# A change to a kernel

A Trainium2 kernel in raw Bass. Each change is traced through the code before it is run; then its result is given, and at the end why.

## The inputs

The reference program's inputs, by name, type and shape:

~~~text
x: float32 [6250, 64]
src: int32 [100000]
dst: int32 [100000]
edge_attr_32: float32 [100000, 32]
edge_type_2: int32 [100000]
L0_gnn_relation_emb: float32 [2, 64]
L0_gnn_att_w: float32 [128, 1]
L0_gnn_att_b: float32 [1]
L0_gnn_W_w: float32 [64, 64]
L0_gnn_W_b: float32 [64]
L1_gnn_ew1: float32 [160, 64]
L1_gnn_eb1: float32 [64]
L1_gnn_ew2: float32 [64, 64]
L1_gnn_eb2: float32 [64]
L1_gnn_nw1: float32 [128, 64]
L1_gnn_nb1: float32 [64]
L1_gnn_nw2: float32 [64, 64]
L1_gnn_nb2: float32 [64]
~~~

## The kernel

This version passes the check below. Parts that the changes do not touch are left out, as marked.

~~~python
import concourse.bass as bass
from concourse import mybir
from contextlib import ExitStack
f32 = mybir.dt.float32
i32 = mybir.dt.int32
bf16 = mybir.dt.bfloat16
ALU = mybir.AluOpType
ACT = mybir.ActivationFunctionType
AX = mybir.AxisListType
N = 6250
E = 100000
D = 64
A = 32
P = 128
HI = -(-N // P)
TG = 16
GE = TG * P
EG = -(-E // GE)
EJ = EG * TG
TAIL = (E - (EG - 1) * GE) // TG
WIN = 2 * P
NB = HI + 1
B2 = 3 * NB // 4
ST = 832
SG = ST // TG
SS = ST + TG
FULL = E // P
R = D + A + 4
KEY, DST, TYP0, TYP1 = range(D + A, R)
TT = 7
C7 = 7
NC = HI // C7
W = D + 1
SLOTS = TG
L1B = 7
RANK_STEPS = 8
SPLIT_STEPS = 4
EPS = 1e-05
# ... lines 39 to 41 left out
def bass_gnn_two_layers(nc, x, src, dst, attr, etype, rel, att_w, att_b, WT, W_b,
                        ew1, eb1, ew2, eb2, nw1, nb1, nw2, nb2, out):
    sorted_rec = nc.dram_tensor("sorted_rec", (P * SS, R), f32, kind="Internal").ap()
    q_table = nc.dram_tensor("q_table", (HI * P, D), f32, kind="Internal").ap()
    tile_dram = nc.dram_tensor("tile_dram", (2, TT * P), i32, kind="Internal").ap()
# ... lines 47 to 49 left out
    with ctx:
        def sb(name, shape, dt=f32):
            return ctx.enter_context(nc.sbuf_tensor(name, shape, dt))
        def sem(name):
            return ctx.enter_context(nc.semaphore(name))
        def sems(name, n):
            return [sem(f"{name}{k}") for k in range(n)]
        def merged(ap):
            return ap.rearrange("p a b -> p (a b)")
# ... lines 59 to 75 left out
        count = sb("count", [P, NB])
# ... lines 77 to 83 left out
        before = sb("before", [P, NB])
# ... lines 85 to 110 left out
        ident = sb("ident", [P, P])
        ident_h = sb("ident_h", [P, P], bf16)
        hot_all = sb("hot_all", [P, 2, TG * P])
        hot = [hot_all[:, s, :].rearrange("p (t e) -> p t e", e=P) for s in range(2)]
        win_hot = [hot_all[:, s, :].bitcast(bf16).rearrange("p (w e) -> p w e", w=2) for s in range(2)]
        both = [sb(f"both{s}", [P, TG, 2 * D]) for s in range(2)]
        zeros = sb("zeros", [P, 512], bf16)
        zero_rec = sb("zero_rec", [P, 1, R])
        acc0 = sb("acc0", [P, HI + SLOTS, 2 * D])
        junk_dve, junk_act, hi_h = (merged(acc0[:, 8 * n:8 * n + 4, :]).bitcast(bf16)[:, 0:EJ] for n in range(3))
        xs = sb("xs", [P, HI, D])
        att = sb("att", [P, 2, HI])
# ... lines 123 to 128 left out
        W65 = sb("W65", [W, D])
        Eab = sb("Eab", [W, 2 * D])
        ec_blk = sb("ec_blk", [P, 4, D])
        ew2_65 = sb("ew2_65", [W, D])
        na65 = sb("na65", [W, D])
        nb64 = sb("nb64", [D, D])
        nw2_65 = sb("nw2_65", [W, D])
        eps = sb("eps", [P, 1])
        x1 = sb("x1", [P, HI, W])
        x1T = early[0:W, :]
        ptab = sb("ptab", [P, HI, D])
        acc1 = sb("acc1", [P, HI + 3 * L1B, W])
        aggr = [sb(f"aggr{s}", [P, C7, W]) for s in range(2)]
        part = [hot_all[:, 0, r * C7 * D:(r + 1) * C7 * D].rearrange("p (h d) -> p h d", d=D) for r in range(2)]
        tmp, th = (merged(both[s][:, 0:4, :])[:, 0:C7 * D].rearrange("p (h d) -> p h d", d=D) for s in range(2))
        mean = sb("mean", [P, C7])
        var = sb("var", [P, HI])
        dev = sb("dev", [P, HI])
        rstd = sb("rstd", [P, HI])
        srec1 = [merged(rec[s][:, :, :])[:, 0:TG * (A + 4)].rearrange("p (t r) -> p t r", r=A + 4) for s in range(2)]
        qrow = [merged(both[s][:, 0:8, :]).rearrange("p (t d) -> p t d", d=D) for s in range(2)]
        pre = [merged(both[s][:, 8:16, :]).rearrange("p (t d) -> p t d", d=D) for s in range(2)]
        attrT = [acc0[:, 8 * s:8 * s + 4, :] for s in range(2)]
        hrow = [merged(acc0[:, 16 + 10 * s:16 + 10 * s + 9, :])[:, 0:TG * W].rearrange("p (t w) -> p t w", w=W) for s in range(2)]
        hotT = acc0[:, 36:52, :]
        q_out = merged(acc0[:, 40:65, :])[:, 0:HI * D].rearrange("p (h d) -> p h d", d=D)
        agT = hot_all[0:D, 0, 0:C7 * P]
        hidT = hot_all[0:W, 0, P * 8:P * 8 + C7 * P]
        hT = hot_all[0:W, 1, 0:C7 * P]
        nT = hT
        psum = ctx.enter_context(nc.psum_tensor("psum", [P, 8, 512], f32))
        banks = psum[:, :, :].rearrange("p b n -> p (b n)")
        win_T = [banks[:, 1024 * s:1024 * (s + 1)].bitcast(bf16) for s in range(2)]
        CW = C7 * P
        pair = lambda b: banks[:, 512 * b:512 * b + CW]
# ... lines 164 to 194 left out
        agg_step = sem("agg_step")
        n_agg = sem("n_agg")
        n_T1 = sem("n_T1")
        n_T1c = sem("n_T1c")
        n_lin = sem("n_lin")
        n_th = sem("n_th")
        n_step = sem("n_step")
        n_dev = sem("n_dev")
        n_x1 = sem("n_x1")
        n_T2 = sem("n_T2")
        n_T2c = sem("n_T2c")
        n_pq = sem("n_pq")
        n_p = sem("n_p")
        n_q = sem("n_q")
# ... lines 209 to 229 left out
        f_hidc = sem("f_hidc")
        f_out = sem("f_out")
        f_step = sem("f_step")
        f_dev = sem("f_dev")
        f_ready = sem("f_ready")
        stored = sem("stored")
        at = {}
        block = ctx.enter_context(nc.Block())
        def zero_last_tiles(eng, start, stop, done):
            eng.wait_ge(prep, at["ends"])
            eng.wait_ge(tail_zeroed, 16)
            ends = [eng.alloc_register(f"end{k}") for k in range(C7)]
            with eng.Fori(start, stop) as i:
                eng.load(ends, ends_i[0:1, bass.ts(i, C7)])
                for k in range(C7):
                    end = eng.snap(ends[k], min_val=0, max_val=ST - 1)
                    eng.dma_start(by_tile[:, bass.ds(end, 1), :], zero_rec[:, :, :]).then_inc(done, 16)
        @block.vector
        def _(dve):
            def chain(semaphore, start=0):
                n = [0]
                def step(ins):
                    n[0] += 1
                    ins.then_inc(semaphore, 1)
                    dve.wait_ge(semaphore, start + n[0])
                return step, n
# ... lines 256 to 310 left out
                def rstep(ins):
                    m[0] += 1
                    ins.then_inc(rank_step, 1)
                    dve.wait_ge(rank_step, g * RANK_STEPS + m[0])
# ... lines 315 to 328 left out
            def window_matrices(g, s, n_slot):
                dve.wait_ge(dstT_done, g + 1)
                if n_slot is not None:
                    dve.wait_ge(x_rows_done, g - 1)
                for w in range(2):
                    ins = dve.tensor_scalar(win_hot[s][:, w, :], win_T[s], iota_w[:, w:w + 1], None, ALU.is_equal)
                ins.then_inc(win_hot_ready, 1)
            def split_window(g, s, n_slot):
                m = [0]
                def sstep(ins):
                    m[0] += 1
                    ins.then_inc(split_step, 1)
                    dve.wait_ge(split_step, g * SPLIT_STEPS + m[0])
# ... lines 342 to 348 left out
            def indices(g, s, n_slot):
                if n_slot is not None:
                    dve.wait_ge(x_gathered[s], 16 * TG * n_slot)
                dve.tensor_copy(gidx[s][:, :], meta[:, bass.ts(g, TG), 1]).then_inc(xidx_ready, 1)
            def places(fast):
                def group(g, s, n_slot):
                    if fast:
                        window_matrices(g, s, n_slot)
                        split_window(g, s, n_slot)
                    else:
                        indices(g, s, n_slot)
                    rank(g, s, n_slot)
# ... lines 361 to 391 left out
            at["att"] = n[0]
            dve.memset(acc0[:, :, :], 0.0).then_inc(added0, 1)
            for s in range(2):
                dve.memset(aggr[s][:, :, D:W], 1.0)
# ... lines 396 to 398 left out
            def hot_matrix(s, key):
                return dve.tensor_tensor(hot[s][:, :, :], iota_bc, key.unsqueeze(2).to_broadcast([P, TG, P]), ALU.is_equal)
            def edges0(g, s, n_slot, first):
                dve.wait_ge(srec0_in[s], 16 * n_slot)
                if not first:
                    dve.wait_ge(sums0, g - 1)
                hot_matrix(s, rec[s][:, :, KEY]).then_inc(hot0_ready, 1)
            def add0(g, s):
                h0 = dve.value_load(tile_hi[0:1, bass.ds(g * TG, 1)], min_val=0, max_val=HI - 1)
                dve.wait_ge(sums0, g + 1)
                dve.wait_ge(added0, g + 1)
                view = merged(acc0[:, :, :])[:, bass.ds(h0 * (2 * D), SLOTS * 2 * D)]
                dve.tensor_tensor(view, banks[:, 2048 * s:2048 * s + SLOTS * 2 * D], view, ALU.add).then_inc(added0, 1)
            dve.wait_ge(table_in, 32)
            for s in range(2):
# ... lines 414 to 417 left out
                    add0(2 * i + s - 2, s)
            for s in range(2):
                add0(SG - 2 + s, s)
            def centre(rstep, rows, target, hs):
                rstep(dve.tensor_reduce(mean[:, :], rows, AX.X, ALU.add))
                rstep(dve.tensor_scalar(mean[:, :], mean[:, :], 1.0 / D, None, ALU.mult))
                rstep(dve.tensor_tensor(target, rows, mean[:, :].unsqueeze(2).to_broadcast([P, C7, D]), ALU.subtract))
                rstep(dve.tensor_tensor(tmp[:, :, :], target, target, ALU.mult))
                rstep(dve.tensor_reduce(var[:, hs], tmp[:, :, :], AX.X, ALU.add))
            step, n = chain(n_step)
            chunks = [slice(c * C7, (c + 1) * C7) for c in range(NC)]
            for c, hs in enumerate(chunks):
                dve.wait_ge(n_th, c + 1)
                step(dve.tensor_tensor(th[:, :, :], th[:, :, :], xs[:, hs, :], ALU.add))
                centre(step, th[:, :, :], x1[:, hs, 0:D], hs)
                at["th", c] = n[0] - 2
            at["var"] = n[0]
            dve.wait_ge(n_dev, 1)
            step(dve.reciprocal(rstd[:, :], dev[:, :]))
            for c in range(NC + 1):
                if c < NC:
                    hs = chunks[c]
                    dve.tensor_tensor(x1[:, hs, 0:D], x1[:, hs, 0:D], rstd[:, hs].unsqueeze(2).to_broadcast([P, C7, D]), ALU.mult).then_inc(n_x1, 1)
                if c >= 1:
                    dve.wait_ge(n_p, c)
                    dve.tensor_copy(q_out[:, chunks[c - 1], :], pair(4 + 2 * ((c - 1) % 2)).rearrange("p (h w) -> p h w", w=2 * D)[:, :, D:2 * D]).then_inc(n_q, 1)
            def edges1(g, s, n_slot, first):
                dve.wait_ge(srec1_in[s], 16 * n_slot)
                if not first:
                    dve.wait_ge(rows1_in[s], 16 * TG * (n_slot - 1))
                dve.tensor_copy(gidx[s][:, :], srec1[s][:, :, DST - D]).then_inc(idx1_ready, 1)
                if not first:
                    dve.wait_ge(sums1, g - 1)
                hot_matrix(s, srec1[s][:, :, KEY - D]).then_inc(hot1_ready, 1)
            def add_q(g, s, n_slot, first):
                dve.wait_ge(rows1_in[s], 16 * TG * n_slot)
                for q in range(4):
                    dve.wait_ge(pre_done, 4 * g + q + 1)
                    if not first:
                        dve.wait_ge(h_ready, 4 * g + q - 7)
                    dve.tensor_tensor(pre[s][:, 4 * q:4 * q + 4, :],
                                      psum[:, 6 + q % 2, 0:4 * D].rearrange("p (t d) -> p t d", d=D),
                                      qrow[s][:, 4 * q:4 * q + 4, :], ALU.add).then_inc(pre_added, 1)
            def add1(g):
                h0 = dve.value_load(tile_hi[0:1, bass.ds(g * TG, 1)], min_val=0, max_val=HI - 1)
                dve.wait_ge(sums1, g + 1)
                dve.wait_ge(added1, g + 1)
                view = merged(acc1[:, :, :])[:, bass.ds(h0 * W, 3 * L1B * W)].rearrange("p (b n) -> p b n", b=3)
                dve.tensor_tensor(view, psum[:, 0:3, 0:L1B * W], view, ALU.add).then_inc(added1, 1)
            for s in range(2):
                edges1(s, s, 1, True)
# ... lines 469 to 478 left out
                add_q(SG - 2 + s, s, SG // 2, False)
                add1(SG - 2 + s)
            step, n = chain(f_step)
            for c, hs in enumerate(chunks):
                dve.wait_ge(f_out, c + 1)
                step(dve.tensor_tensor(th[:, :, :], psum[:, 6 + c % 2, 0:C7 * D].rearrange("p (h d) -> p h d", d=D), x1[:, hs, 0:D], ALU.add))
                at["out", c] = n[0]
                centre(step, th[:, :, :], xs[:, hs, :], hs)
            at["var1"] = n[0]
            dve.wait_ge(f_dev, 1)
            step(dve.reciprocal(rstd[:, :], dev[:, :]))
            for hs in chunks:
                dve.tensor_tensor(xs[:, hs, :], xs[:, hs, :], rstd[:, hs].unsqueeze(2).to_broadcast([P, C7, D]), ALU.mult).then_inc(f_ready, 1)
        @block.sync
        def _(sp):
            sp.wait_ge(memset_done, 3)
            for a, t, done in ((src, src_i, src_loaded), (dst, dst_i, loaded), (etype, typ_i, loaded)):
                full = a[0:(EG - 1) * GE].rearrange("(g p k) -> p g k", p=P, k=TG)
                sp.dma_start(t[:, 0:EG - 1, :], full).then_inc(done, 16)
                sp.dma_start(t[0:TAIL, EG - 1, :], a[(EG - 1) * GE:E].rearrange("(p k) -> p k", k=TG)).then_inc(done, 16)
            sp.wait_ge(memset_done, 15)
            sp.wait_ge(src_loaded, 32)
            last = (HI - 1) * P
            sp.dma_start(xs[:, 0:HI - 1, :], x[0:last, :].rearrange("(h p) d -> p h d", p=P)).then_inc(node_in, 16)
            sp.dma_start(xs[0:N - last, HI - 1, :], x[last:N, :]).then_inc(node_in, 16)
            sp.dma_start(attw_b[:, :, :], att_w.rearrange("(h d) o -> o h d", h=2).to_broadcast([P, 2, D])).then_inc(node_in, 16)
            sp.dma_start(attb_b[:, :], att_b.unsqueeze(0).to_broadcast([P, 1])).then_inc(node_in, 16)
            sp.dma_start(rel_b[:, :, :], rel.unsqueeze(0).to_broadcast([P, 2, D])).then_inc(node_in, 16)
            for w, b, t in ((WT, W_b, W65[:, :]), (ew1[0:D, :], eb1, Eab[:, 0:D]), (ew2, eb2, ew2_65[:, :]),
                            (nw1[0:D, :], nb1, na65[:, :]), (nw2, nb2, nw2_65[:, :])):
                sp.dma_start(t[0:D, :], w).then_inc(node_in, 16)
                sp.dma_start(t[D:W, :], b.unsqueeze(0)).then_inc(node_in, 16)
            sp.dma_start(Eab[0:D, D:2 * D], ew1[D:2 * D, :]).then_inc(node_in, 16)
            sp.dma_start(nb64[:, :], nw1[D:2 * D, :]).then_inc(node_in, 16)
            for q in range(4):
                sp.dma_start(ec_blk[A * q:A * (q + 1), q, :], ew1[2 * D:2 * D + A, :]).then_inc(node_in, 16)
            attr_v = attr.rearrange("e a -> (e a)")
            def load_attr(g, s):
                sp.dma_start(merged(attr_in[s][:, :, :]),
                             attr_v[bass.ts(g, GE * A)].rearrange("(p n) -> p n", p=P)).then_inc(attr_loaded[s], 16)
            def load_window(g, s):
                first = sp.value_load(win_i[0:1, bass.ds(g, 1)], min_val=0, max_val=N - WIN)
                sp.dma_start(xwin[s][:, :, :], x[bass.ds(first, WIN), :].rearrange("(w p) d -> p w d", p=P)).then_inc(xwin_in[s], 16)
# ... lines 522 to 555 left out
            def load_sorted0(g, s):
                sp.dma_start(merged(rec[s][:, :, :]), by_lane[:, bass.ts(g, TG * R)]).then_inc(srec0_in[s], 16)
            def load_sorted1(g, s):
                sp.dma_start(srec1[s], by_tile[:, bass.ts(g, TG), D:R]).then_inc(srec1_in[s], 16)
# ... lines 560 to 570 left out
            for c in range(NC):
                sp.wait_ge(n_q, c + 1)
                sp.dma_start(q_table.rearrange("(h p) d -> p h d", p=P)[:, c * C7:(c + 1) * C7, :],
                             q_out[:, c * C7:(c + 1) * C7, :]).then_inc(q_stored, 16)
            with sp.Fori(1, SG // 2) as i:
                for s in range(2):
# ... lines 577 to 579 left out
            for c in range(NC):
                sp.wait_ge(f_ready, c + 1)
                rows = min(C7 * P, N - c * C7 * P)
                full = rows // P
                o = out[c * C7 * P:c * C7 * P + full * P, :].rearrange("(h p) d -> p h d", p=P)
                sp.dma_start(o, xs[:, c * C7:c * C7 + full, :]).then_inc(stored, 16)
                if rows % P:
                    sp.dma_start(out[N - rows % P:N, :], xs[0:rows % P, HI - 1, :]).then_inc(stored, 16)
            sp.wait_ge(stored, 16 * (NC + 1))
        @block.gpsimd
        def _(pool):
# ... lines 591 to 602 left out
            pool.memset(first_row[:, :], 0.0).then_inc(memset_done, 1)
            pool.memset(zeros[:, :], 0.0).then_inc(memset_done, 1)
            pool.memset(ec_blk[:, :, :], 0.0).then_inc(memset_done, 1)
            pool.memset(eps[:, :], EPS).then_inc(memset_done, 1)
            pool.memset(Eab[:, :], 0.0).then_inc(memset_done, 1)
            pool.memset(xs[:, HI - 1, :], 0.0).then_inc(memset_done, 1)
            pool.wait_ge(memset_done, 15)
            pool.memset(reset[:, :, 0:1], 0.0).then_inc(memset_done, 1)
# ... lines 611 to 620 left out
            landed = pool.alloc_register("landed")
            def gather(table, rows, index, done):
                for k in range(TG):
                    pool.indirect_dma_start(
                        out=rows[:, k, 0:D], out_offset=None, in_=table,
                        in_offset=bass.IndirectOffsetOnAxis(ap=index[:, k:k + 1], axis=0)).then_inc(done, 16)
            def scatter(s):
                for k in range(TG):
                    pool.indirect_dma_start(
                        out=sorted_rec, out_offset=bass.IndirectOffsetOnAxis(ap=place[s][:, k:k + 1], axis=0),
                        in_=rec[s][:, k, :], in_offset=None).then_inc(scattered[s], 16)
            def scatters(fast):
# ... lines 633 to 635 left out
                def one(s, first=False):
                    pool.reg_add(group, group, 1)
                    if not fast:
                        pool.wait_ge(zeroed, 16)
                        pool.wait_ge(xidx_ready, group)
                        if not first:
                            pool.wait_ge(scattered[s], used)
                        gather(x, rec[s], gidx[s], x_gathered[s])
                        pool.wait_ge(zeroed, 16)
# ... lines 645 to 672 left out
            def types0(g, s, n_slot, first):
                pool.wait_ge(srec0_in[s], 16 * n_slot)
                if not first:
                    pool.wait_ge(sums0, g - 1)
                for r, word in enumerate((TYP0, TYP1)):
                    ins = pool.tensor_tensor(both[s][:, :, r * D:(r + 1) * D], rec[s][:, :, 0:D],
                                             rec[s][:, :, word].unsqueeze(2).to_broadcast([P, TG, D]), ALU.mult)
                ins.then_inc(both0_ready, 1)
            for s in range(2):
                types0(s, s, 1, True)
            with pool.Fori(1, SG // 2) as i:
                for s in range(2):
                    types0(2 * i + s, s, i + 1, False)
            pool.wait_ge(att_ready, 1)
            pool.wait_ge(added0, SG + 1)
            for c in range(NC):
                hs = slice(c * C7, (c + 1) * C7)
                for r in range(2):
                    if c >= 1:
                        pool.wait_ge(n_agg, c)
                    pool.tensor_tensor(part[r][:, :, :], acc0[:, hs, r * D:(r + 1) * D],
                                       att[:, r, hs].unsqueeze(2).to_broadcast([P, C7, D]), ALU.mult).then_inc(agg_step, 1)
                pool.wait_ge(agg_step, 2 * c + 2)
                if c >= 2:
                    pool.wait_ge(n_T1, c - 1)
                pool.tensor_tensor(aggr[c % 2][:, :, 0:D], part[0][:, :, :], part[1][:, :, :], ALU.add).then_inc(n_agg, 1)
            pool.wait_ge(q_stored, 16 * NC)
            pool.wait_ge(sums0, SG)
            for s in range(2):
# ... lines 702 to 705 left out
            with pool.Fori(1, SG // 2) as i:
                for s in range(2):
# ... lines 708 to 710 left out
                    pool.wait_ge(idx1_ready, group)
                    pool.wait_ge(pre_added, used)
                    gather(q_table, qrow[s], gidx[s], rows1_in[s])
        @block.scalar
        def _(act):
            act.wait_ge(memset_done, 4)
            act.wait_ge(src_loaded, 32)
            act.dma_start(by_tile[:, FULL:SS, :], zero_rec[:, :, :].to_broadcast([P, SS - FULL, R])).then_inc(tail_zeroed, 16)
            act.wait_ge(prep, at["hi"])
            for k, b in enumerate(range(B2, NB)):
# ... lines 721 to 725 left out
            def make_rec(g, s, n_slot, fast):
                act.wait_ge(attr_loaded[s], 16 * (1 if n_slot is None else n_slot + 1))
                if n_slot is not None:
                    act.wait_ge(scattered[s], 16 * TG * n_slot)
                act.activation(rec[s][:, :, D:D + A], attr_in[s][:, :, :], ACT.Copy)
                ins = act.activation(rec[s][:, :, D + A:R], meta[:, bass.ts(g, TG), :], ACT.Copy)
                if fast:
                    act.wait_ge(x_rows_done, g + 1)
                    ins = act.activation(rec[s][:, :, 0:D], banks[:, 2048 + 1024 * s:3072 + 1024 * s].rearrange("p (t d) -> p t d", d=D), ACT.Copy)
                ins.then_inc(rec_ready, 1)
            def records(fast):
                make_rec(0, 0, None, fast)
                make_rec(1, 1, None, fast)
                with act.Fori(1, EG // 2) as i:
                    for s in range(2):
                        make_rec(2 * i + s, s, i, fast)
                make_rec(EG - 1, 0, EG // 2, fast)
# ... lines 743 to 746 left out
            with act.Else():
                records(False)
            act.wait_ge(att_step, at["att"])
            for r in range(2):
                ins = act.activation(att[:, r, :], xw[:, :], ACT.Sigmoid, bias=relw[:, r:r + 1])
            ins.then_inc(att_ready, 1)
            for c in range(NC + 1):
                if c >= 1:
                    act.wait_ge(n_lin, c)
                    if c >= 2:
                        act.wait_ge(n_step, at["th", c - 2])
                    act.activation(th[:, :, :], psum[:, 2 + (c - 1) % 2, 0:C7 * D].rearrange("p (h d) -> p h d", d=D), ACT.Tanh).then_inc(n_th, 1)
                if c < NC:
                    act.wait_ge(n_T1, c + 1)
                    act.activation(nT[:, :], pair(0)[0:W], ACT.Copy).then_inc(n_T1c, 1)
            act.wait_ge(n_step, at["var"])
            act.activation(dev[:, :], var[:, :], ACT.Sqrt, bias=eps[:, :], scale=1.0 / D).then_inc(n_dev, 1)
            for c in range(NC + 1):
                if c < NC:
                    act.wait_ge(n_T2, c + 1)
                    act.activation(x1T[:, c * CW:(c + 1) * CW], pair(2 * (c % 2))[0:W], ACT.Copy).then_inc(n_T2c, 1)
                if c >= 1:
                    act.wait_ge(n_pq, c)
                    act.activation(ptab[:, (c - 1) * C7:c * C7, :], pair(4 + 2 * ((c - 1) % 2)).rearrange("p (h w) -> p h w", w=2 * D)[:, :, 0:D], ACT.Copy).then_inc(n_p, 1)
            act.wait_ge(q_stored, 16 * NC)
            for s in range(2):
                act.activation(hrow[s][:, :, D:W], ones[:, 0:TG].unsqueeze(2), ACT.Copy).then_inc(ones_set, 1)
            def edge_group(g, s, n_slot, first):
                act.wait_ge(srec1_in[s], 16 * n_slot)
                if not first:
                    act.wait_ge(attrT_done, g - 1)
                act.activation(attr_in[s][:, :, :], srec1[s][:, :, 0:A], ACT.Copy).then_inc(attr_packed, 1)
                act.wait_ge(attrT_done, g + 1)
                if not first:
                    act.wait_ge(pre_done, 4 * (g - 1))
                act.activation(attrT[s], psum[:, 5, :].rearrange("p (q e) -> p q e", e=P), ACT.Copy).then_inc(attrT_copied, 1)
                for q in range(4):
                    act.wait_ge(hotT_done, 4 * g + q + 1)
                    if not (first and s == 0):
                        act.wait_ge(pre_done, 4 * g + q - 3)
                    act.activation(hotT[:, 4 * q:4 * q + 4, :], psum[:, 3 + q % 2, :].rearrange("p (t e) -> p t e", e=P), ACT.Copy).then_inc(hotT_copied, 1)
                for q in range(4):
                    act.wait_ge(pre_added, 4 * g + q + 1)
# ... lines 790 to 797 left out
            act.wait_ge(sums1, SG)
            act.activation(hidT[D:W, :], x1T[D:W, 0:CW], ACT.Copy).then_inc(ones_set, 1)
            for c in range(NC + 2):
                if 0 <= c - 2 < NC:
                    act.wait_ge(f_hid, c - 1)
                    act.activation(hidT[0:D].rearrange("p (b n) -> p b n", b=2), psum[0:D, 4:6, 0:CW // 2], ACT.Relu).then_inc(f_hidc, 1)
                if 0 <= c - 1 < NC:
                    act.wait_ge(f_ag, c)
                    act.activation(agT.rearrange("p (b n) -> p b n", b=2), psum[0:D, 2:4, 0:CW // 2], ACT.Copy).then_inc(f_agc, 1)
                if c < NC:
                    act.wait_ge(f_T, c + 1)
                    act.activation(hT, pair(0)[0:W], ACT.Copy).then_inc(f_Tc, 1)
            act.wait_ge(f_step, at["var1"])
            act.activation(dev[:, :], var[:, :], ACT.Sqrt, bias=eps[:, :], scale=1.0 / D).then_inc(f_dev, 1)
        @block.tensor
        def _(pe):
            pe.wait_ge(memset_done, MEMSETS)
            pe.wait_ge(prep, at["count"])
            pe.matmul(psum[:, 0, 0:NB], lower[:, :], count[:, :], start=True, stop=True)
            pe.matmul(psum[:, 0, 64:64 + NB], ones[:, :], count[:, :], start=True, stop=True).then_inc(sums_ready, 1)
            pe.wait_ge(prep, at["dst"])
            pe.matmul(psum[:, 1, 0:EG], first_row[:, :],
                      meta[:, :, 1].rearrange("p (g k) -> p g k", k=TG)[:, :, 0], start=True, stop=True).then_inc(sums_ready, 1)
            pe.wait_ge(prep, at["outside"])
            pe.matmul(psum[:, 2, 0:1], ones[:, :], outside[:, :], start=True, stop=True).then_inc(sums_ready, 1)
            def dst_rows(g, s, first=False):
                if not first:
                    pe.wait_ge(win_hot_ready, g - 1)
                for k in range(TG):
                    ins = pe.transpose(win_T[s][:, k * P:(k + 1) * P],
                                       in_win[:, bass.ds(g * TG + k, 1)].to_broadcast([P, P]), ident_h[:, :])
                ins.then_inc(dstT_done, 1)
            def x_rows(g, s, n_slot):
                pe.wait_ge(win_hot_ready, g + 1)
                pe.wait_ge(split_step, (g + 1) * SPLIT_STEPS)
                if n_slot is not None:
                    pe.wait_ge(rec_ready, g - 1)
                for k in range(TG):
                    for n in range(6):
                        ins = pe.matmul(banks[:, 2048 + 1024 * s + k * D:2048 + 1024 * s + (k + 1) * D],
                                        win_hot[s][:, n // 3, k * P:(k + 1) * P], xpart[s][:, n % 3, n // 3, :],
                                        start=(n == 0), stop=(n == 5))
                ins.then_inc(x_rows_done, 1)
# ... lines 841 to 857 left out
            def load_tiles(regs, table, g, top):
                pe.load(regs, table[0:1, bass.ts(g, TG)])
                return [pe.snap(r, min_val=0, max_val=top) for r in regs]
            def sums_of_group0(g, s, first):
                slots = load_tiles(slot_regs, tile_slot, g, SLOTS - 1)
                if not first:
                    pe.wait_ge(added0, g)
                for b in range(4):
                    pe.matmul(psum[:, 4 * s + b, :], zeros[:, 0:P], zeros[:, :], start=True, stop=False, skip_group_check=True)
                pe.wait_ge(hot0_ready, g + 1)
                pe.wait_ge(both0_ready, g + 1)
                for k in range(TG):
                    ins = pe.matmul(banks[:, 2048 * s:2048 * s + 2048][:, bass.ts(slots[k], 2 * D)], hot[s][:, k, :], both[s][:, k, :],
                                    start=False, stop=True, skip_group_check=True)
                ins.then_inc(sums0, 1)
# ... lines 873 to 877 left out
                    sums_of_group0(2 * i + s, s, False)
            pe.wait_ge(node_in, 16 * 21)
            pe.wait_ge(added0, SG + 1)
            for c in range(NC + 1):
                if c >= 1:
                    pe.wait_ge(n_T1c, c)
                    if c >= 3:
                        pe.wait_ge(n_th, c - 2)
                    for h in range(C7):
                        ins = pe.matmul(psum[:, 2 + (c - 1) % 2, h * D:(h + 1) * D], nT[:, h * P:(h + 1) * P], W65[:, :], start=True, stop=True)
                    ins.then_inc(n_lin, 1)
                if c < NC:
                    pe.wait_ge(n_agg, c + 1)
                    for h in range(C7):
                        ins = pe.transpose(banks[0:W, h * P:(h + 1) * P], aggr[c % 2][:, h, :], ident[:, :])
                    ins.then_inc(n_T1, 1)
            pe.wait_ge(n_th, NC)
            for c in range(NC + 1):
                if c < NC:
                    pe.wait_ge(n_x1, c + 1)
                    if c >= 2:
                        pe.wait_ge(n_T2c, c - 1)
                    for h in range(C7):
                        ins = pe.transpose(pair(2 * (c % 2))[0:W, h * P:(h + 1) * P], x1[:, c * C7 + h, :], ident[:, :])
                    ins.then_inc(n_T2, 1)
                if c >= 1:
                    pe.wait_ge(n_T2c, c)
                    if c >= 3:
                        pe.wait_ge(n_p, c - 2)
                        pe.wait_ge(n_q, c - 2)
                    for h in range(C7):
                        t = (c - 1) * C7 + h
                        ins = pe.matmul(pair(4 + 2 * ((c - 1) % 2))[:, h * P:(h + 1) * P], x1T[:, t * P:(t + 1) * P], Eab[:, :], start=True, stop=True)
                    ins.then_inc(n_pq, 1)
            pe.wait_ge(n_q, NC)
            pe.wait_ge(n_p, NC)
            ptab_w = merged(ptab[:, :, :])
            def slot_at(v):
                return v * W + (v // L1B) * (512 - L1B * W)
# ... lines 917 to 927 left out
                def transpose_hot(q):
                    if not (first and s == 0 and q < 2):
                        pe.wait_ge(hotT_copied, 4 * g + q - 1)
                    for k in range(4):
                        ins = pe.transpose(psum[:, 3 + q % 2, k * P:(k + 1) * P], hot[s][:, 4 * q + k, :], ident[:, :])
                    ins.then_inc(hotT_done, 1)
                def values(q):
                    if q == 0:
                        pe.wait_ge(attrT_copied, g + 1)
                    if not (first and s == 0 and q < 2):
                        pe.wait_ge(pre_added, 4 * g + q - 1)
                    bank = psum[:, 6 + q % 2, 0:4 * D]
                    pe.matmul(bank, attrT[s][:, q, :], merged(ec_blk[:, :, :]), start=True, stop=False, skip_group_check=True)
                    pe.wait_ge(hotT_copied, 4 * g + q + 1)
                    for k in range(4):
                        ins = pe.matmul(bank[:, k * D:(k + 1) * D], hotT[:, 4 * q + k, :],
                                        ptab_w[:, bass.ts(his[4 * q + k], D)], start=False, stop=True, skip_group_check=True)
                    ins.then_inc(pre_done, 1)
# ... lines 946 to 971 left out
            H = CW // 2
# ... lines 973 to 1004 left out
MEMSETS = 21
_INS = ["x", "src", "dst", "edge_attr_32", "edge_type_2", "L0_gnn_relation_emb", "L0_gnn_att_w", "L0_gnn_att_b",
        "L0_gnn_W_wT", "L0_gnn_W_b", "L1_gnn_ew1", "L1_gnn_eb1", "L1_gnn_ew2", "L1_gnn_eb2", "L1_gnn_nw1",
        "L1_gnn_nb1", "L1_gnn_nw2", "L1_gnn_nb2"]
def kernel(**inputs):
# ... lines 1010 to 1015 left out
    for name in _INS:
        a = np.ascontiguousarray(inputs[name])
        arrays[f"in_{name}"] = a
        args.append(nc.dram_tensor(f"in_{name}", a.shape, mybir.dt.from_np(a.dtype), kind="ExternalInput").ap())
    out = nc.dram_tensor("out_nodes", (N, D), f32, kind="ExternalOutput").ap()
# ... lines 1021 to 1024 left out
~~~

## The check

Each version is built for the chip and then run in the instruction-level simulator with its race detector on. The run must end, and the outputs must be finite and agree with the reference within bounds. A version can fail by a data race, a semaphore race, a deadlock, NaN or inf, wrong values, a read of memory that it has not written, or a refusal by the build. The simulator fills memory that was never written with NaN and refuses most reads of bytes that still belong to an earlier tile.

## Change 1, to the kernel above

~~~diff
--- before.py
+++ after.py
@@ -133,18 +133,18 @@
         na65 = sb("na65", [W, D])
         nb64 = sb("nb64", [D, D])
         nw2_65 = sb("nw2_65", [W, D])
-        eps = sb("eps", [P, 1])
         x1 = sb("x1", [P, HI, W])
         x1T = early[0:W, :]
         ptab = sb("ptab", [P, HI, D])
         acc1 = sb("acc1", [P, HI + 3 * L1B, W])
         aggr = [sb(f"aggr{s}", [P, C7, W]) for s in range(2)]
         part = [hot_all[:, 0, r * C7 * D:(r + 1) * C7 * D].rearrange("p (h d) -> p h d", d=D) for r in range(2)]
-        tmp, th = (merged(both[s][:, 0:4, :])[:, 0:C7 * D].rearrange("p (h d) -> p h d", d=D) for s in range(2))
+        th = [merged(both[s][:, 0:4, :])[:, 0:C7 * D].rearrange("p (h d) -> p h d", d=D) for s in range(2)]
+        tmp = merged(both[0][:, 4:8, :])[:, 0:C7 * D].rearrange("p (h d) -> p h d", d=D)
         mean = sb("mean", [P, C7])
-        var = sb("var", [P, HI])
-        dev = sb("dev", [P, HI])
-        rstd = sb("rstd", [P, HI])
+        var = [sb(f"var{s}", [P, C7]) for s in range(2)]
+        power = sb("power", [P, C7])
+        rstd = [sb(f"rstd{s}", [P, C7]) for s in range(2)]
         srec1 = [merged(rec[s][:, :, :])[:, 0:TG * (A + 4)].rearrange("p (t r) -> p t r", r=A + 4) for s in range(2)]
         qrow = [merged(both[s][:, 0:8, :]).rearrange("p (t d) -> p t d", d=D) for s in range(2)]
         pre = [merged(both[s][:, 8:16, :]).rearrange("p (t d) -> p t d", d=D) for s in range(2)]
@@ -155,7 +155,7 @@
         agT = hot_all[0:D, 0, 0:C7 * P]
         hidT = hot_all[0:W, 0, P * 8:P * 8 + C7 * P]
         hT = hot_all[0:W, 1, 0:C7 * P]
-        nT = hT
+        nT = [hT, hot_all[0:W, 1, 8 * P:8 * P + C7 * P]]
         psum = ctx.enter_context(nc.psum_tensor("psum", [P, 8, 512], f32))
         banks = psum[:, :, :].rearrange("p b n -> p (b n)")
         win_T = [banks[:, 1024 * s:1024 * (s + 1)].bitcast(bf16) for s in range(2)]
@@ -199,7 +199,7 @@
         n_lin = sem("n_lin")
         n_th = sem("n_th")
         n_step = sem("n_step")
-        n_dev = sem("n_dev")
+        n_rstd = sem("n_rstd")
         n_x1 = sem("n_x1")
         n_T2 = sem("n_T2")
         n_T2c = sem("n_T2c")
@@ -230,7 +230,7 @@
         f_hidc = sem("f_hidc")
         f_out = sem("f_out")
         f_step = sem("f_step")
-        f_dev = sem("f_dev")
+        f_rstd = sem("f_rstd")
         f_ready = sem("f_ready")
         stored = sem("stored")
         at = {}
@@ -418,29 +418,30 @@
                     add0(2 * i + s - 2, s)
             for s in range(2):
                 add0(SG - 2 + s, s)
-            def centre(rstep, rows, target, hs):
-                rstep(dve.tensor_reduce(mean[:, :], rows, AX.X, ALU.add))
-                rstep(dve.tensor_scalar(mean[:, :], mean[:, :], 1.0 / D, None, ALU.mult))
-                rstep(dve.tensor_tensor(target, rows, mean[:, :].unsqueeze(2).to_broadcast([P, C7, D]), ALU.subtract))
-                rstep(dve.tensor_tensor(tmp[:, :, :], target, target, ALU.mult))
-                rstep(dve.tensor_reduce(var[:, hs], tmp[:, :, :], AX.X, ALU.add))
+            def centre(nstep, rows, target, b):
+                nstep(dve.tensor_reduce(mean[:, :], rows, AX.X, ALU.add))
+                nstep(dve.tensor_scalar(mean[:, :], mean[:, :], 1.0 / D, None, ALU.mult))
+                nstep(dve.tensor_tensor(target, rows, mean[:, :].unsqueeze(2).to_broadcast([P, C7, D]), ALU.subtract))
+                nstep(dve.tensor_tensor(tmp[:, :, :], target, target, ALU.mult))
+                nstep(dve.tensor_reduce(var[b][:, :], tmp[:, :, :], AX.X, ALU.add))
+                nstep(dve.tensor_scalar(var[b][:, :], var[b][:, :], 1.0 / D, EPS, ALU.mult, ALU.add))
+            def scale(target, b):
+                return dve.tensor_tensor(target, target, rstd[b][:, :].unsqueeze(2).to_broadcast([P, C7, D]), ALU.mult)
             step, n = chain(n_step)
             chunks = [slice(c * C7, (c + 1) * C7) for c in range(NC)]
-            for c, hs in enumerate(chunks):
-                dve.wait_ge(n_th, c + 1)
-                step(dve.tensor_tensor(th[:, :, :], th[:, :, :], xs[:, hs, :], ALU.add))
-                centre(step, th[:, :, :], x1[:, hs, 0:D], hs)
-                at["th", c] = n[0] - 2
-            at["var"] = n[0]
-            dve.wait_ge(n_dev, 1)
-            step(dve.reciprocal(rstd[:, :], dev[:, :]))
-            for c in range(NC + 1):
+            for c in range(NC + 2):
                 if c < NC:
-                    hs = chunks[c]
-                    dve.tensor_tensor(x1[:, hs, 0:D], x1[:, hs, 0:D], rstd[:, hs].unsqueeze(2).to_broadcast([P, C7, D]), ALU.mult).then_inc(n_x1, 1)
-                if c >= 1:
-                    dve.wait_ge(n_p, c)
-                    dve.tensor_copy(q_out[:, chunks[c - 1], :], pair(4 + 2 * ((c - 1) % 2)).rearrange("p (h w) -> p h w", w=2 * D)[:, :, D:2 * D]).then_inc(n_q, 1)
+                    rows = th[c % 2][:, :, :]
+                    dve.wait_ge(n_th, c + 1)
+                    step(dve.tensor_tensor(rows, rows, xs[:, chunks[c], :], ALU.add))
+                    centre(step, rows, x1[:, chunks[c], 0:D], c % 2)
+                    at["var", c] = n[0]
+                if 1 <= c <= NC:
+                    dve.wait_ge(n_rstd, c)
+                    scale(x1[:, chunks[c - 1], 0:D], (c - 1) % 2).then_inc(n_x1, 1)
+                if c >= 2:
+                    dve.wait_ge(n_p, c - 1)
+                    dve.tensor_copy(q_out[:, chunks[c - 2], :], pair(4).rearrange("p (h w) -> p h w", w=2 * D)[:, :, D:2 * D]).then_inc(n_q, 1)
             def edges1(g, s, n_slot, first):
                 dve.wait_ge(srec1_in[s], 16 * n_slot)
                 if not first:
@@ -479,16 +480,17 @@
                 add_q(SG - 2 + s, s, SG // 2, False)
                 add1(SG - 2 + s)
             step, n = chain(f_step)
-            for c, hs in enumerate(chunks):
-                dve.wait_ge(f_out, c + 1)
-                step(dve.tensor_tensor(th[:, :, :], psum[:, 6 + c % 2, 0:C7 * D].rearrange("p (h d) -> p h d", d=D), x1[:, hs, 0:D], ALU.add))
-                at["out", c] = n[0]
-                centre(step, th[:, :, :], xs[:, hs, :], hs)
-            at["var1"] = n[0]
-            dve.wait_ge(f_dev, 1)
-            step(dve.reciprocal(rstd[:, :], dev[:, :]))
-            for hs in chunks:
-                dve.tensor_tensor(xs[:, hs, :], xs[:, hs, :], rstd[:, hs].unsqueeze(2).to_broadcast([P, C7, D]), ALU.mult).then_inc(f_ready, 1)
+            for c in range(NC + 1):
+                if c < NC:
+                    rows = th[0][:, :, :]
+                    dve.wait_ge(f_out, c + 1)
+                    step(dve.tensor_tensor(rows, psum[:, 6 + c % 2, 0:C7 * D].rearrange("p (h d) -> p h d", d=D), x1[:, chunks[c], 0:D], ALU.add))
+                    at["out", c] = n[0]
+                    centre(step, rows, xs[:, chunks[c], :], c % 2)
+                    at["var1", c] = n[0]
+                if c >= 1:
+                    dve.wait_ge(f_rstd, c)
+                    scale(xs[:, chunks[c - 1], :], (c - 1) % 2).then_inc(f_ready, 1)
         @block.sync
         def _(sp):
             sp.wait_ge(memset_done, 3)
@@ -603,7 +605,7 @@
             pool.memset(first_row[:, :], 0.0).then_inc(memset_done, 1)
             pool.memset(zeros[:, :], 0.0).then_inc(memset_done, 1)
             pool.memset(ec_blk[:, :, :], 0.0).then_inc(memset_done, 1)
-            pool.memset(eps[:, :], EPS).then_inc(memset_done, 1)
+            pool.memset(power[:, :], -0.5).then_inc(memset_done, 1)
             pool.memset(Eab[:, :], 0.0).then_inc(memset_done, 1)
             pool.memset(xs[:, HI - 1, :], 0.0).then_inc(memset_done, 1)
             pool.wait_ge(memset_done, 15)
@@ -683,19 +685,27 @@
             with pool.Fori(1, SG // 2) as i:
                 for s in range(2):
                     types0(2 * i + s, s, i + 1, False)
+            def roots(c, ready, count, used, done):
+                pool.wait_ge(ready, count)
+                if c >= 2:
+                    pool.wait_ge(used, c - 1)
+                pool.tensor_tensor(rstd[c % 2][:, :], var[c % 2][:, :], power[:, :], ALU.pow).then_inc(done, 1)
             pool.wait_ge(att_ready, 1)
             pool.wait_ge(added0, SG + 1)
-            for c in range(NC):
-                hs = slice(c * C7, (c + 1) * C7)
-                for r in range(2):
-                    if c >= 1:
-                        pool.wait_ge(n_agg, c)
-                    pool.tensor_tensor(part[r][:, :, :], acc0[:, hs, r * D:(r + 1) * D],
-                                       att[:, r, hs].unsqueeze(2).to_broadcast([P, C7, D]), ALU.mult).then_inc(agg_step, 1)
-                pool.wait_ge(agg_step, 2 * c + 2)
-                if c >= 2:
-                    pool.wait_ge(n_T1, c - 1)
-                pool.tensor_tensor(aggr[c % 2][:, :, 0:D], part[0][:, :, :], part[1][:, :, :], ALU.add).then_inc(n_agg, 1)
+            for c in range(NC + 3):
+                if c < NC:
+                    hs = slice(c * C7, (c + 1) * C7)
+                    for r in range(2):
+                        if c >= 1:
+                            pool.wait_ge(n_agg, c)
+                        pool.tensor_tensor(part[r][:, :, :], acc0[:, hs, r * D:(r + 1) * D],
+                                           att[:, r, hs].unsqueeze(2).to_broadcast([P, C7, D]), ALU.mult).then_inc(agg_step, 1)
+                    pool.wait_ge(agg_step, 2 * c + 2)
+                    if c >= 2:
+                        pool.wait_ge(n_T1, c - 1)
+                    pool.tensor_tensor(aggr[c % 2][:, :, 0:D], part[0][:, :, :], part[1][:, :, :], ALU.add).then_inc(n_agg, 1)
+                if c >= 3:
+                    roots(c - 3, n_step, at["var", c - 3], n_x1, n_rstd)
             pool.wait_ge(q_stored, 16 * NC)
             pool.wait_ge(sums0, SG)
             for s in range(2):
@@ -711,6 +721,8 @@
                     pool.wait_ge(idx1_ready, group)
                     pool.wait_ge(pre_added, used)
                     gather(q_table, qrow[s], gidx[s], rows1_in[s])
+            for c in range(NC):
+                roots(c, f_step, at["var1", c], f_ready, f_rstd)
         @block.scalar
         def _(act):
             act.wait_ge(memset_done, 4)
@@ -750,24 +762,26 @@
             for r in range(2):
                 ins = act.activation(att[:, r, :], xw[:, :], ACT.Sigmoid, bias=relw[:, r:r + 1])
             ins.then_inc(att_ready, 1)
-            for c in range(NC + 1):
-                if c >= 1:
-                    act.wait_ge(n_lin, c)
-                    if c >= 2:
-                        act.wait_ge(n_step, at["th", c - 2])
-                    act.activation(th[:, :, :], psum[:, 2 + (c - 1) % 2, 0:C7 * D].rearrange("p (h d) -> p h d", d=D), ACT.Tanh).then_inc(n_th, 1)
+            for c in range(NC + 3):
                 if c < NC:
                     act.wait_ge(n_T1, c + 1)
-                    act.activation(nT[:, :], pair(0)[0:W], ACT.Copy).then_inc(n_T1c, 1)
-            act.wait_ge(n_step, at["var"])
-            act.activation(dev[:, :], var[:, :], ACT.Sqrt, bias=eps[:, :], scale=1.0 / D).then_inc(n_dev, 1)
-            for c in range(NC + 1):
-                if c < NC:
-                    act.wait_ge(n_T2, c + 1)
-                    act.activation(x1T[:, c * CW:(c + 1) * CW], pair(2 * (c % 2))[0:W], ACT.Copy).then_inc(n_T2c, 1)
-                if c >= 1:
-                    act.wait_ge(n_pq, c)
-                    act.activation(ptab[:, (c - 1) * C7:c * C7, :], pair(4 + 2 * ((c - 1) % 2)).rearrange("p (h w) -> p h w", w=2 * D)[:, :, 0:D], ACT.Copy).then_inc(n_p, 1)
+                    if c >= 2:
+                        act.wait_ge(n_lin, c - 1)
+                    act.activation(nT[c % 2], pair(0)[0:W], ACT.Copy).then_inc(n_T1c, 1)
+                if 0 <= c - 1 < NC:
+                    k = c - 1
+                    act.wait_ge(n_lin, k + 1)
+                    if k >= 2:
+                        act.wait_ge(n_step, at["var", k - 2])
+                    act.activation(th[k % 2][:, :, :], psum[:, 6 + k % 2, 0:C7 * D].rearrange("p (h d) -> p h d", d=D), ACT.Tanh).then_inc(n_th, 1)
+                if 0 <= c - 2 < NC:
+                    k = c - 2
+                    act.wait_ge(n_T2, k + 1)
+                    act.activation(x1T[:, k * CW:(k + 1) * CW], pair(2)[0:W], ACT.Copy).then_inc(n_T2c, 1)
+                if 0 <= c - 3 < NC:
+                    k = c - 3
+                    act.wait_ge(n_pq, k + 1)
+                    act.activation(ptab[:, k * C7:(k + 1) * C7, :], pair(4).rearrange("p (h w) -> p h w", w=2 * D)[:, :, 0:D], ACT.Copy).then_inc(n_p, 1)
             act.wait_ge(q_stored, 16 * NC)
             for s in range(2):
                 act.activation(hrow[s][:, :, D:W], ones[:, 0:TG].unsqueeze(2), ACT.Copy).then_inc(ones_set, 1)
@@ -807,8 +821,6 @@
                 if c < NC:
                     act.wait_ge(f_T, c + 1)
                     act.activation(hT, pair(0)[0:W], ACT.Copy).then_inc(f_Tc, 1)
-            act.wait_ge(f_step, at["var1"])
-            act.activation(dev[:, :], var[:, :], ACT.Sqrt, bias=eps[:, :], scale=1.0 / D).then_inc(f_dev, 1)
         @block.tensor
         def _(pe):
             pe.wait_ge(memset_done, MEMSETS)
@@ -878,37 +890,39 @@
                     sums_of_group0(2 * i + s, s, False)
             pe.wait_ge(node_in, 16 * 21)
             pe.wait_ge(added0, SG + 1)
-            for c in range(NC + 1):
-                if c >= 1:
-                    pe.wait_ge(n_T1c, c)
-                    if c >= 3:
-                        pe.wait_ge(n_th, c - 2)
-                    for h in range(C7):
-                        ins = pe.matmul(psum[:, 2 + (c - 1) % 2, h * D:(h + 1) * D], nT[:, h * P:(h + 1) * P], W65[:, :], start=True, stop=True)
-                    ins.then_inc(n_lin, 1)
+            for c in range(NC + 3):
                 if c < NC:
                     pe.wait_ge(n_agg, c + 1)
+                    if c >= 1:
+                        pe.wait_ge(n_T1c, c)
                     for h in range(C7):
                         ins = pe.transpose(banks[0:W, h * P:(h + 1) * P], aggr[c % 2][:, h, :], ident[:, :])
                     ins.then_inc(n_T1, 1)
-            pe.wait_ge(n_th, NC)
-            for c in range(NC + 1):
+                if 0 <= c - 3 < NC:
+                    k = c - 3
+                    pe.wait_ge(n_T2c, k + 1)
+                    if k >= 1:
+                        pe.wait_ge(n_p, k)
+                        pe.wait_ge(n_q, k)
+                    for h in range(C7):
+                        t = k * C7 + h
+                        ins = pe.matmul(pair(4)[:, h * P:(h + 1) * P], x1T[:, t * P:(t + 1) * P], Eab[:, :], start=True, stop=True)
+                    ins.then_inc(n_pq, 1)
                 if c < NC:
-                    pe.wait_ge(n_x1, c + 1)
+                    pe.wait_ge(n_T1c, c + 1)
                     if c >= 2:
-                        pe.wait_ge(n_T2c, c - 1)
+                        pe.wait_ge(n_th, c - 1)
                     for h in range(C7):
-                        ins = pe.transpose(pair(2 * (c % 2))[0:W, h * P:(h + 1) * P], x1[:, c * C7 + h, :], ident[:, :])
+                        ins = pe.matmul(psum[:, 6 + c % 2, h * D:(h + 1) * D], nT[c % 2][:, h * P:(h + 1) * P], W65[:, :], start=True, stop=True)
+                    ins.then_inc(n_lin, 1)
+                if 0 <= c - 2 < NC:
+                    k = c - 2
+                    pe.wait_ge(n_x1, k + 1)
+                    if k >= 1:
+                        pe.wait_ge(n_T2c, k)
+                    for h in range(C7):
+                        ins = pe.transpose(pair(2)[0:W, h * P:(h + 1) * P], x1[:, k * C7 + h, :], ident[:, :])
                     ins.then_inc(n_T2, 1)
-                if c >= 1:
-                    pe.wait_ge(n_T2c, c)
-                    if c >= 3:
-                        pe.wait_ge(n_p, c - 2)
-                        pe.wait_ge(n_q, c - 2)
-                    for h in range(C7):
-                        t = (c - 1) * C7 + h
-                        ins = pe.matmul(pair(4 + 2 * ((c - 1) % 2))[:, h * P:(h + 1) * P], x1T[:, t * P:(t + 1) * P], Eab[:, :], start=True, stop=True)
-                    ins.then_inc(n_pq, 1)
             pe.wait_ge(n_q, NC)
             pe.wait_ge(n_p, NC)
             ptab_w = merged(ptab[:, :, :])
~~~

### Trace

1. The diff, in order.
 - Buffers: `eps` and `dev` go. `th` becomes two views, `both[0][:,0:4]` and `both[1][:,0:4]`. `tmp` moves to `both[0][:,4:8]`. `var` and `rstd` become pairs of [P,7], and `power` [P,7] is new.
 - `nT` becomes a pair in `hot_all[0:W,1,...]`, columns 0:896 and 1024:1920.
 - Semaphores: `n_dev` becomes `n_rstd`, `f_dev` becomes `f_rstd`.
 - Vector: the sum/centre, scale and `q_out` passes merge into one loop of NC+2 = 9 trips. The final norm merges into NC+1 = 8 trips.
 - Pool: `power` takes the `eps` memset. `roots` is added, and the aggregate loop runs 10 trips.
 - Scalar: both layer 0 loops merge into 10 trips, and both Sqrt activations go.
 - Tensor: both loops merge. T1 uses banks 0-1, T2 banks 2-3, pq banks 4-5 and the linear product banks 6/7.

2. Sizes. `C7*D` is 448 and four rows of `both` give 512, so `th` and `tmp` fit and are disjoint. `nT[1]` ends at 1920, below 2048. `part` lies in `hot_all[:,0,0:896]`, apart from both `nT` views. One memset replaces another, so the count 21 holds.

3. Is `var ** -0.5` right? Vector writes `var/D + EPS` as its sixth centre step, then Pool raises it to `power` = -0.5. That equals the old reciprocal of Sqrt. All operands are fp32 SBUF, which GpSimd may access; the Trainium skill does not say whether `pow` is accepted there. `power` is written on Pool before the printed `pool.wait_ge(memset_done, 15)`, long before `roots`.

4. Can the layer 0 loops block each other? Vector trip 1 needs `n_rstd` 1, from Pool trip 3, whose aggregate needs `n_T1` 2 from PE trip 1. PE trip 2 issues T1(2) before T2(0), so Pool trip 4 gets `n_T1` 3. PE trip 3 does T1(3), pq(0), lin(3), T2(1). T2(1) needs `n_x1` 2, which needs `n_rstd` 2 from Pool trip 4. Vector trip 2 scales chunk 1 before it waits for `n_p` 1. Scalar trip 3 reaches `n_p` 1 after `n_T1` 4, `n_lin` 3, `n_T2` 2 and `n_pq` 1, all available. The last trips only drain the pipeline: Pool trip 9 does roots(6), Vector trip 7 scales chunk 6 and Vector trip 8 copies chunk 6. No cycle.

5. Are the doubled small buffers reused safely? Vector trip 2 rewrites `var[0]` after trip 1 waited on `n_rstd` 1, so roots(0) has read it. roots(2) rewrites `rstd[0]` after `n_x1` 1. Tanh k=2 rewrites `th[0]` after `at["var",0]`, which covers every reader. `nT[0]` is rewritten at c=2 after `n_lin` 1. These close.

6. PSUM. lin(2) writes bank 6 after `n_th` 1. T1(1) writes banks 0-1 after `n_T1c` 1. T2(1) writes banks 2-3 after `n_T2c` 1. pq(1) writes banks 4-5 after `n_p` 1 and `n_q` 1, so both readers are finished. Vector and Scalar both read banks 4-5, but Vector waits on `n_p`, so those reads are ordered too. The Trainium skill's PSUM page names any two engines on one bank and quadrant as a collision; none remains here.

7. What did the removed phase boundary protect? `q_out` is `merged(acc0[:, 40:65, :])[:, 0:HI*D]`, so it lies over `acc0`. Each `acc0` tile has 128 columns, and a `q_out` chunk has 448. Chunk 0 covers flat columns 5120 to 5567, tiles 40 to the middle of 43. Chunk 1 covers 5568 to 6015, the middle of tile 43 to tile 46.
 Pool reads `acc0[:, hs, r*D:(r+1)*D]`. Trip 5 reads tiles 35 to 41, and trip 6 reads tiles 42 to 48. So `q_out` chunk 0 overlaps both trips' inputs. Before the change, the first `q_out` copy came after all seven `n_th`, hence after all seven aggregates.

8. Does a new wait order the Vector write of `q_out` chunk 0 after Pool trip 5? Vector trip 2 has `n_th` 3, `n_rstd` 2 and `n_p` 1. `n_th` 3 reaches back to `n_agg` 3. `n_p` 1 follows Scalar trip 3's waits: `n_T1` 4 reaches `n_agg` 4, and `n_T2` 2 reaches `n_x1` 2 and again `n_rstd` 2. `n_rstd` 2 is roots(1), issued by Pool in trip 4, after aggregate 4. The strongest fact is therefore `n_agg` 5 (chunks 0 to 4). Nothing carries completion of trip 5's multiplies, which come after roots(1) on Pool.
 In the other direction, Pool trip 5 waits on `n_agg` 5, `agg_step` and `n_T1` 4; none depends on `n_q`. Tiles 40 and 41 are read by Pool and written by Vector with no order.

9. Does the next trip escape? `q_out` chunk 1 at Vector trip 3 waits `n_rstd` 3 (Pool trip 5, roots(2)) and `n_p` 2. The latter reaches `n_T1` 5, so `n_agg` 5. Pool trip 6 reads tiles 42 to 48 after roots(2). Chunk 1 writes tiles 43 to 46, so a second unordered pair exists. Chunk 0 against trip 6, tiles 42 and 43, is a third. If the write lands first, layer 0 aggregates are also wrong for the last nodes.

10. `x1T` is `early[0:W, :]`, written earlier than before. The lines that define `early` are left out, so its other users cannot be judged.

11. Final norm. `th[0]` and `tmp` lie in `qrow[0]`, whose gathers were awaited by `add_q` and which only Vector reads. Each chunk's centre steps wait in turn, so `th[0]` reuse is ordered. roots(c) waits on `at["var1",c]` and, from c=2, on `f_ready` c-1. Vector trip c waits on `f_rstd` c before the next overwrite of the same `var`. `f_ready` still reaches 7 for the stores.

12. Weighing. Slot reuse, banks and progress hold. The fault is the Vector copy into `q_out` chunks 0 and 1, which alias `acc0` tiles 40 to 46, against Pool's reads in trips 5 and 6. The missing order holds on every schedule, while wrong values depend on timing. A detector of unordered accesses should report it first. The forecast is a data race on `acc0`.

Verdict before the run: it fails with a data race (chance of passing: 5 in 100).

### Result

The version failed with a data race.

~~~text
RaceCondition: Single-core race (core 0)
WRITE(acc0) without proper synchronization with prior op READ(acc0) which is Pool instruction #946, but this WRITE is only synchronized with Pool instructions through #945.
Prior Instruction I-2624 :  PL TensorTensor wait:S[n_agg]>=5 out=[dt.float32@hot_all_set:[[4096, 128], [1, 448]]] in=[dt.float32@acc0_set+4480:[[8320, 128], [128, 7], [1, 64]], dt.float32@att_set+35:[[98, 128], [1, 7], [0, 64]]] op=AluOpType.mult  update:S[agg_step]++1
Current Instruction I-812 : DVE TensorCopy wait:S[n_p]>=1 out=[dt.float32@acc0_set+5120:[[8320, 128], [1, 448]]] in=[dt.float32@psum_set+2112:[[4096, 128], [128, 7], [1, 64]]]  update:S[n_q]++1
~~~

## Trying a fix

Steps 7 to 9 found it: I-812 writes `q_out` chunk 0 at `acc0` offset 5120 while Pool's I-2624, after `n_agg` 5, reads from 4480. Chunks 1 and 2 also meet trip 6's tiles. With `q_out` left where it is, a repair must order all aggregates before the first copy; `n_agg` at `NC` does so.

~~~diff
--- before.py
+++ after.py
@@ -441,4 +441,5 @@
                     scale(x1[:, chunks[c - 1], 0:D], (c - 1) % 2).then_inc(n_x1, 1)
                 if c >= 2:
+                    dve.wait_ge(n_agg, NC)
                     dve.wait_ge(n_p, c - 1)
                     dve.tensor_copy(q_out[:, chunks[c - 2], :], pair(4).rearrange("p (h w) -> p h w", w=2 * D)[:, :, D:2 * D]).then_inc(n_q, 1)
~~~

All Pool reads of `acc0` complete before `n_agg` 7. The new risk is deadlock in Vector trip 2. Pool trip 6 needs `n_T1` 5 and roots(2). PE trip 4 gives T1(4) after `n_x1` 2, `n_agg` 5 and `n_T1c` 4; Vector has finished centre(2) and scaled chunk 1 before the wait. None needs `n_q`, so progress holds. The left-out definition of `early`, and `ALU.pow` on Pool, remain the main risks. Chance of passing: 85 in 100.

The patched version passed the check.

The run confirms that Vector's wait on `n_agg` at `NC` ends the race without a deadlock; the patched version was not run on a chip. It cures the fault. The try's "must order all aggregates" asks slightly too much: only the multiplies read `acc0`, and the last aggregate's add reads `part`. A wait for `agg_step` 14 would cover the same reads of `acc0`. Chunk 2 does "meet trip 6's tiles", but `n_rstd` 4 already ordered it, through roots(3) in Pool trip 6.

## Why change 1 failed

The deciding rule comes from the message: a write by one compute engine needs a wait that covers another compute engine's earlier read of the same bytes. The passing kernel had one, because Vector's first loop waited for all seven `n_th`, hence for all seven aggregates, before any copy into `q_out`.

A chip can be harmed too: the Trainium skill's architecture page calls unsynchronised access to the same memory by parallel engines a real hazard. Wrong values there were not run.

The trace in hindsight. The forecast was right. Steps 7 and 8 decided it, down to tile 40, Pool trip 5 and `roots(1)` as the last covered instruction. Step 9's extra pairs are not named by the message; in the patched version the same wait orders them, since it stands before the first copy. Step 3's doubt about `pow` on Pool is settled for the build and simulator by the patched version, not for the chip. Step 10's doubt about `early` rested on left-out lines; the simulator accepts that use in the patched version.

To carry over. When separate phases are merged into one pipelined loop, expand each view aliased onto a buffer that the earlier phase still reads or writes, and compare, chunk by chunk, the columns it touches with the last access that the remaining waits cover.
